# A change to a kernel

A Trainium2 kernel in raw Bass. Each change is traced through the code before it is run; then its result is given, and at the end why.

## The inputs

From the reference program:

~~~python
kernel_name = 'mk_xattn_ffn_d4_seqx_r8_df6a52'
~~~

The reference program's inputs, by name, type and shape:

~~~text
x: float32 [8, 56, 256]
ctx_2048: float32 [8, 1500, 256]
itok_BxS_0_1023: int32 [8, 56]
mask_BxS2_bk0: bool [8, 1500]
mask_BxS2_ff1: float32 [8, 1500]
L0_xattn_W_kvc: float32 [256, 64]
L0_xattn_W_dq: float32 [256, 96]
L0_xattn_W_uq: float32 [96, 2048]
L0_xattn_W_qr: float32 [96, 1024]
L0_xattn_W_uk: float32 [64, 2048]
L0_xattn_W_kr: float32 [64, 64]
L0_xattn_W_uv: float32 [64, 2048]
L0_xattn_W_o: float32 [2048, 256]
L0_ffn_W1: float32 [1024, 256]
L0_ffn_W2: float32 [256, 1024]
L1_ffn_gate_w: float32 [16, 256]
L1_ffn_expert_gate_up: float32 [16, 352, 256]
L1_ffn_expert_down: float32 [16, 256, 176]
L1_ffn_shared_gate_up: float32 [1408, 256]
L1_ffn_shared_down: float32 [256, 704]
L1_ffn_shared_gate_vec: float32 [1, 256]
L2_xattn_Wq: float32 [256, 256]
L2_xattn_bq: float32 [256]
L2_xattn_Wk: float32 [256, 256]
L2_xattn_bk: float32 [256]
L2_xattn_Wv: float32 [256, 256]
L2_xattn_bv: float32 [256]
L2_xattn_Wqf: float32 [64, 16]
L2_xattn_Wkf: float32 [64, 16]
L2_xattn_Wo: float32 [256, 256]
L2_xattn_bo: float32 [256]
L2_ffn_w_gate: float32 [704, 256]
L2_ffn_w_up: float32 [704, 256]
L2_ffn_w_down: float32 [256, 704]
L2_ffn_up_reorder_index: int32 [256]
L2_ffn_down_reorder_index: int32 [704]
L3_xattn_Wq: float32 [256, 2048]
L3_xattn_Wk: float32 [256, 2048]
L3_xattn_Wv: float32 [256, 2048]
L3_xattn_Wo: float32 [2048, 256]
L3_ffn_gate_w: float32 [256, 8]
L3_ffn_w_gate_up: float32 [8, 256, 1024]
L3_ffn_w_down: float32 [8, 512, 256]
L3_ffn_shared_gate_up: float32 [256, 1024]
L3_ffn_shared_down: float32 [512, 256]
~~~

## The kernel

This version passes the check below. Parts that the changes do not touch are left out, as marked.

~~~python
from contextlib import ExitStack
import numpy as np
import concourse.bass as bass
from concourse import mybir
F32 = mybir.dt.float32
BF16 = mybir.dt.bfloat16
I32 = mybir.dt.int32
U32 = mybir.dt.uint32
U8 = mybir.dt.uint8
ACT = mybir.ActivationFunctionType
ALU = mybir.AluOpType
AXIS = mybir.AxisListType
REDUCE = bass.bass_isa.ReduceOp
P = 128
B, S, D = 8, 56, 256
SP = 64
PAIRS = B // 2
T = B * SP
TOK = B * S
DC = D // P
# ... lines 21 to 52 left out
class Core:
# ... lines 54 to 60 left out
        self.ident = sb("ident", [P, P])
# ... lines 62 to 69 left out
        self.psum = ctx.enter_context(nc.psum_tensor("psum", [P, 8, 512], F32))
        self.stage_sems = []
        self.const_ready = self.sem("const_ready")
        self.dve_step = self.sem("dve_step")
# ... lines 74 to 119 left out
    def first_context_hi(self, act):
        act.sem_inc(self.t_hi_ready, AHEAD)
        act.wait_ge(self.memory_t_in[0], DMA)
        for c in range(DC):
            act.copy(self.t_parts[0][:, c, :], self.ctx_t[:, 0, c, :]).then_inc(self.t_hi_ready, 1)
        act.wait_ge(self.memory_w_in, 5 * DMA)
        for full, hi, _lo in self.memory_w_splits():
            act.copy(hi, full).then_inc(self.memory_w_hi, 1)
# ... lines 128 to 150 left out
    def new_norm(self, turned=True):
# ... lines 152 to 158 left out
    def row_stats(self, dve, link, a):
# ... lines 160 to 165 left out
        dve.tensor_scalar(self.var_eps[:, 2 * a:2 * a + 2], self.mean_var[:, 2 * a:2 * a + 2, 1], EPS, None,
                          ALU.add).then_inc(self.ln_stats, 1)
# ... lines 168 to 178 left out
    def keep_busy(self, pe, n, bank=5):
        for _ in range(n):
            pe.matmul(self.psum[:, bank, :], self.idle[:, 0:P], self.idle[:, :], start=True, stop=True)
# ... lines 182 to 218 left out
H, HD = 16, 128
KVC, QC, R = 64, 96, 64
WIN = 9
GQ = 14
GROUPS = S // GQ
GR = GQ * WIN
HH = H // 2
ROW0 = GQ * HH
def window_attention(core):
    nc, dram, ps = core.nc, core.dram, core.psum
    k_ln = core.new_norm()
    dve0, Z = core.dve_n, AHEAD
    scale = 1.0 / float(np.sqrt(np.float32(HD + R)))
    ctx = ExitStack()
    with ctx:
# ... lines 234 to 245 left out
        w_o = sb("w_o", [P, H, D])
# ... lines 247 to 270 left out
        vals = sb("vals", [GR, 2, GROUPS, KVC])
# ... lines 272 to 277 left out
        lat = sb("lat", [P, HH, T])
# ... lines 279 to 311 left out
        lat_ready = sem("w_lat_ready")
        out_mm = sem("w_out_mm")
# ... lines 314 to 320 left out
        def _(sp):
            sp.dma_start(core.ident[:, :], dram["c_ident"]).then_inc(core.const_ready, DMA)
# ... lines 323 to 332 left out
            for dst, src in ((w_uv_t, "w_uv_t"), (w_o, "w_o")):
                sp.dma_start(dst[:, :, :], dram[src]).then_inc(out_in, DMA)
        @block.gpsimd
        def _(pool):
# ... lines 337 to 349 left out
            pool.wait_ge(q_rot, 2 * HH)
            pool.wait_ge(q_abs, 1 + 2 * HH)
# ... lines 352 to 359 left out
        def _(pe):
# ... lines 361 to 384 left out
            for j in range(HH):
# ... lines 386 to 388 left out
                bank = 3 * (j % 2)
                pe.matmul(packed(ps[:, bank, 0:TOK]), w_abs[:, j * P:(j + 1) * P], lq, start=True, stop=True)
                for k in range(2):
                    ins = pe.matmul(packed(ps[:, bank + 1 + k, 0:TOK]), w_qr[:, k, j * P:(j + 1) * P], lq,
                                    start=True, stop=True)
                ins.then_inc(q_mm, 1)
            def value_output(a):
                if a:
                    pe.wait_ge(comp_ready, 4)
                for j in range(4 * a, 4 * a + 4):
                    for k in range(2):
                        ins = pe.matmul(ps[k * KVC:(k + 1) * KVC, 6 + j // 2 % 2, (j % 2) * D:(j % 2 + 1) * D],
                                        w_uv_t[:, j + k * HH, :], w_o[:, j + k * HH, :], start=True, stop=True)
                ins.then_inc(comp_mm, 1)
            def turn_rows(b):
# ... lines 404 to 408 left out
                for c, done in ((2, 0), (0, 1), (1, 2)):
                    if done and b >= 3:
                        pe.wait_ge(prob_t_ready, Z + 2 * (b - 3) + done)
                    for g in range(GROUPS):
                        ins = pe.transpose(ps[:, c, g * GR:(g + 1) * GR], got[:, b % 2, g, c * P:(c + 1) * P],
                                           core.ident[0:GR, 0:GR])
# ... lines 415 to 426 left out
            def turn_keys(b):
                if b >= B:
                    return
                for g in range(GROUPS):
                    ins = pe.transpose(ps[0:GR, 2, g * P:(g + 1) * P], keys[:, b % 2, g * GR:(g + 1) * GR],
                                       core.ident[:, :])
                ins.then_inc(val_mm, 1)
            def score(b):
# ... lines 435 to 439 left out
                for k in range(2):
                    for g in range(GROUPS):
                        ins = pe.matmul(ps[0:ROW0, 5 + k, g * GR:(g + 1) * GR],
                                        q_now[:, b % 2, g, k * HH:(k + 1) * HH, :].rearrange("p h q -> p (h q)"),
                                        keys[:, b % 2, g * GR:(g + 1) * GR], start=True, stop=True)
                ins.then_inc(score_mm, 1)
            def turn_probs(b):
                pe.wait_ge(normed, Z + b + 1)
                for k in range(2):
                    for g in range(GROUPS):
                        ins = pe.transpose(ps[0:GR, k, g * ROW0:(g + 1) * ROW0], prob[:, k, g * GR:(g + 1) * GR],
                                           core.ident[0:ROW0, 0:ROW0])
                    ins.then_inc(prob_turned, 1)
            def mix(b):
                pe.wait_ge(val_ready, Z + b + 1)
                pe.wait_ge(lat_ready, Z + b)
                pe.wait_ge(prob_t_ready, Z + 2 * b + 2)
                for g in range(GROUPS):
                    at = slice(g * ROW0, (g + 1) * ROW0)
                    for k in range(2):
# ... lines 460 to 471 stand in the diff
            pe.wait_ge(q_rot, 2 * HH)
            pe.wait_ge(q_abs, 1 + 2 * HH)
            turn_rows(0)
# ... lines 475 to 480 left out
            turn_keys(0)
            turn_rows(2)
            for b in range(B):
# ... lines 484 to 495 stand in the diff
        def _(act):
            load_rows(act, 0)
            for dst, src in ((w_uq_t, "w_uq_t"), (w_uk_t, "w_uk_t")):
# ... lines 499 to 503 left out
            act.copy(w_abs[:, :], ps[0:QC, 3:5, :].rearrange("p a n -> p (a n)")).then_inc(comp_ready, 1)
            act.wait_ge(q_mm, 1)
            act.copy(q_lat[:, :], ps[0:QC, 7, :]).then_inc(q_abs, 1)
            act.wait_ge(comp_mm, 2)
            act.copy(w_key[:, :, KVC:P], ps[:, 6, 0:2 * P].rearrange("p (c k) -> p c k", c=2)[:, :, 0:R]) \
                .then_inc(comp_ready, 1)
            act.copy(w_key_sw[:, :, :], ps[:, 6, 0:2 * P].rearrange("p (c k) -> p c k", c=2)[:, :, R:P]) \
                .then_inc(comp_ready, 1)
            for j in range(HH):
                act.wait_ge(q_mm, 2 + j)
                for k in range(2):
                    act.copy(q_cat[0:KVC, :, 2 * j + k, :],
                             ps[k * KVC:(k + 1) * KVC, 3 * (j % 2), 0:TOK]
                             .rearrange("p (n q) -> p n q", q=GQ)).then_inc(q_abs, 1)
            def value_output(a):
                act.wait_ge(comp_mm, 3 + a)
                act.copy(w_vo[:, 4 * a:4 * a + 4, :].rearrange("p j n -> p (j n)"),
                         ps[:, 6:8, :].rearrange("p a n -> p (a n)")).then_inc(comp_ready, 1)
            def turned_rows(b):
# ... lines 523 to 526 left out
                for c in range(2):
                    act.copy(got_t[:, c, :], ps[:, c, 0:gt]).then_inc(got_t_ready, 1)
            def latent_keys(b):
# ... lines 530 to 533 left out
                act.copy(keys[0:KVC, b % 2, :], ps[0:KVC, 3, 0:gt]).then_inc(key_latent, 1)
            def values(b):
# ... lines 536 to 539 left out
                act.copy(vals[:, b % 2, :, :],
# ... lines 541 to 551 left out
            def turned_probs(b):
                for k in range(2):
                    act.wait_ge(prob_turned, Z + 2 * b + k + 1)
                    act.wait_ge(lat_mm, Z + b)
                    act.copy(prob_t[:, k, :], ps[0:GR, k, 0:GROUPS * ROW0]).then_inc(prob_t_ready, 1)
# ... lines 557 to 571 left out
        def _(dve):
            link = InOrder(dve, core.dve_step, dve0)
            for x in (key_ready, score_sb, maxed, normed, lat_ready):
# ... lines 575 to 585 left out
            link(dve.tensor_scalar(row_f[:, :], seg_k[:, :], win_k[:, 0:1], 0.0, ALU.add, ALU.max))
            link(dve.tensor_scalar(row_c[:, :], row_f[:, :], float(LK - 1), None, ALU.min))
            dve.tensor_tensor(rows_at[:, :], row_c[:, :], seq_row[:, :], ALU.add).then_inc(rows_known, 1)
            n_g = B * GROUPS
            link(dve.tensor_tensor(kid[:, :, :], seg_r[:, :].unsqueeze(2).to_broadcast([ROW0, n_g, WIN]),
                                   win_r[:, :].unsqueeze(1).to_broadcast([ROW0, n_g, WIN]), ALU.add))
# ... lines 592 to 594 left out
            link(dve.tensor_tensor(mask[:, :, :].rearrange("p n (q w) -> p n q w", w=WIN),
                                   diag[:, :].rearrange("p (q w) -> p q w", w=WIN).unsqueeze(1)
                                   .to_broadcast([ROW0, n_g, GQ, WIN]),
                                   outside[:, :, :].unsqueeze(2).to_broadcast([ROW0, n_g, GQ, WIN]), ALU.add))
            dve.wait_ge(query_in, DMA * 2)
            for j in range(HH):
                bank = 3 * (j % 2)
                dve.wait_ge(q_mm, 2 + j)
                link(dve.tensor_tensor(packed(rope_a[:, :]), packed(ps[:, bank + 1, 0:TOK]),
                                       rope_q[:, 0:1, :].to_broadcast([P, B, S]), ALU.mult))
                link(dve.tensor_tensor(packed(rope_b[:, :]), packed(ps[:, bank + 2, 0:TOK]),
                                       rope_q[:, 1:2, :].to_broadcast([P, B, S]), ALU.mult))
                for k in range(2):
                    r = slice(k * R, (k + 1) * R)
                    dve.tensor_tensor(q_cat[KVC:P, :, 2 * j + k, :],
                                      rope_a[r, :].rearrange("p (n q) -> p n q", q=GQ),
                                      rope_b[r, :].rearrange("p (n q) -> p n q", q=GQ), ALU.add) \
# ... lines 612 to 619 left out
            def rotary_keys(b):
# ... lines 621 to 628 left out
                dve.tensor_tensor(keys[KVC:P, b % 2, :], keys[KVC:P, b % 2, :], key_sin[KVC:P, :], ALU.add) \
                    .then_inc(key_ready, 1)
            def scored(b):
# ... lines 632 to 636 left out
                dve.scalar_tensor_tensor(scores[:, b % 2, :, :], ps[0:ROW0, 5:7, 0:gt], scale,
                                         mask[:, b * GROUPS:(b + 1) * GROUPS, :].rearrange("p g r -> p (g r)")
                                         .unsqueeze(1).to_broadcast([ROW0, 2, gt]),
                                         ALU.mult, ALU.add).then_inc(score_sb, 1)
# ... lines 641 to 650 left out
            def mixed(b):
                dve.wait_ge(lat_mm, Z + b + 1)
                dst = lat[:, :, b * SP:b * SP + S].rearrange("p j (g q) -> p g j q", g=GROUPS)
                dve.tensor_copy(dst, ps[:, 7, 0:GROUPS * ROW0].rearrange("p (g j q) -> p g j q", g=GROUPS, q=GQ)) \
                    .then_inc(lat_ready, 1)
# ... lines 656 to 667 left out
            for a in range(2):
                dve.wait_ge(out_mm, a + 1)
                link(dve.tensor_tensor(core.x_rows[:, 2 * a:2 * a + 2, :].rearrange("p i d -> p (i d)"),
                                       core.x_rows[:, 2 * a:2 * a + 2, :].rearrange("p i d -> p (i d)"),
                                       ps[:, 3 + a, :], ALU.add))
# ... lines 673 to 675 left out
        core.freed = (out_mm, 2)
FF0 = 1024
FT0 = FF0 // P
# ... lines 679 to 681 left out
def lookup_ffn(core):
    nc, dram, ps = core.nc, core.dram, core.psum
# ... lines 684 to 686 left out
    with ctx:
# ... lines 688 to 690 left out
        w2 = sb("f_w2", [P, FT0, D])
        tenths = sb("f_tenths", [P, 2, TOK])
        act_t = sb("f_act_t", [P, FT0, T])
        sem = core.sem
        w1_in, w2_in, up_mm, rounded, acted, out_mm = (sem("f_" + n) for n in
                                               ("w1_in", "w2_in", "up_mm", "rounded", "acted", "out_mm"))
# ... lines 697 to 707 left out
        def _(pe):
# ... lines 709 to 711 left out
            for f in range(FT0):
                if f >= 4:
                    pe.wait_ge(rounded, f - 3)
                for c in range(DC):
# ... lines 716 to 725 stand in the diff
                if i % 2:
                    ins.then_inc(out_mm, 1)
        @block.scalar
        def _(act):
            core.ln_scalar(act, k_ln)
            for f in range(FT0):
                act.wait_ge(rounded, f + 1)
                act.activation(unpad(act_t[:, f, :]), packed(tenths[:, f % 2, :]), ACT.Gelu_apprx_tanh,
                               scale=STEP).then_inc(acted, 1)
            core.first_context_hi(act)
        @block.vector
        def _(dve):
            link = InOrder(dve, core.dve_step, dve0)
            link(dve.memset(act_t[:, :, :], 0.0))
            for f in range(FT0):
                dve.wait_ge(up_mm, f + 1)
                if f >= 2:
                    dve.wait_ge(acted, f - 1)
                t = tenths[:, f % 2, :]
                link(dve.tensor_scalar(t, ps[:, 2 + f % 4, 0:TOK], 1.0 / STEP, QMIN, ALU.mult, ALU.max))
                link(dve.tensor_scalar(t, t, QMAX, ROUND, ALU.min, ALU.add))
                dve.tensor_scalar(t, t, ROUND, None, ALU.subtract).then_inc(rounded, 1)
            core.first_context_lo(dve)
            for a in range(2):
                dve.wait_ge(out_mm, a + 1)
                rows = core.x_rows[:, 2 * a:2 * a + 2, :].rearrange("p i d -> p (i d)")
                link(dve.tensor_tensor(rows, rows, ps[:, (7, 0)[a], :], ALU.add))
# ... lines 753 to 755 left out
        core.freed = (out_mm, 2)
NH2, HD2, FD2 = 16, 16, 64
HP = NH2 // 2
# ... lines 759 to 764 left out
FG = 512
# ... lines 766 to 770 left out
def memory_attention_and_features(core):
    nc, dram, ps = core.nc, core.dram, core.psum
    k_ln = core.new_norm()
    dve0, pool0, Z = core.dve_n, core.pool_n, AHEAD
    fp8 = core.fp8_weights
    ctx = ExitStack()
    with ctx:
# ... lines 778 to 802 left out
        v_now = sb("v_now", [KP, 2, 2, HP, VW])
# ... lines 804 to 806 left out
        names = ("r_in", "mask_in", "scored", "q_staged",
                 "score_mm", "maxed", "mask_read", "exped", "turned", "turned_sb", "out_mm", "added",
                 "kt_mm", "k_hi_ready", "k_lo_ready", "v_mm", "v_sb",
                 "feat_mm", "feat_act", "key_summed", "sum_mm", "sum_sb", "sum_turned", "sum_kept")
        (r_in, mask_in, scored, q_staged,
         score_mm, maxed, mask_read, exped, turned, turned_sb, out_mm, added,
# ... lines 813 to 822 left out
        def _(sp):
# ... lines 824 to 830 left out
            with sp.Fori(1, PAIRS) as n:
# ... lines 832 to 840 left out
                sp.wait_ge(out_mm, Z + n)
# ... lines 842 to 858 left out
        def _(pe):
            for s in (score_mm, turned, out_mm, kt_mm, v_mm, feat_mm, sum_mm, sum_turned):
# ... lines 861 to 877 left out
            def turn_probs(n):
                pe.wait_ge(exped, Z + n + 1)
                pe.wait_ge(feat_act, Z + 2 * KT * (2 * n + 1) - 4)
                for u in range(3):
                    if u == 2:
                        pe.wait_ge(turned_sb, Z + 3 * n + 1)
                    for x in range(4):
                        t = 4 * u + x
                        ins = pe.transpose(ps[0:KP, u % 2, x * P:(x + 1) * P], prob[:, t * KP:(t + 1) * KP],
                                           core.ident[:, :])
                    ins.then_inc(turned, 1)
            def mix(n):
                pe.wait_ge(turned_sb, Z + 3 * n + 3)
# ... lines 891 to 895 left out
                ins.then_inc(out_mm, 1)
# ... lines 897 to 996 left out
        def _(act):
            for s in (exped, turned_sb, k_hi_ready, v_sb, feat_act, sum_sb):
                act.sem_inc(s, Z)
            def split_context(b, n, k):
                act.wait_ge(v_mm, Z + ROUNDS * b)
                act.wait_ge(t_in[k], DMA * (n + 1))
                for c in range(DC):
                    act.copy(t_hi[:, c, :], ctx_t[:, k, c, :]).then_inc(t_hi_ready, 1)
# ... lines 1005 to 1013 left out
            def rounds(b):
                for u in range(ROUNDS):
# ... lines 1016 to 1023 left out
                    for x in range(2):
                        act.wait_ge(feat_mm, Z + KT * b + 2 * u + x + 1)
                        for h in range(2):
                            act.activation(feat[:, u % 2, x, h, :], ps[0:KP, bank_of(u, 2 * x + h), :], ACT.Relu) \
# ... lines 1028 to 1030 left out
            def turned_probs(n):
                for u in range(3):
                    act.wait_ge(turned, Z + 3 * n + u + 1)
                    act.copy(prob_t[:, 4 * u:4 * u + 4, :].rearrange("p t q -> p (t q)"),
                             ps[0:KP, u % 2, :]).then_inc(turned_sb, 1)
            def keep_sums(b):
                act.wait_ge(sum_mm, Z + (ROUNDS + 1) * (b + 1))
                act.wait_ge(sum_turned, Z + b)
                act.copy(sums_sb[:, :], ps[:, 7, :]).then_inc(sum_sb, 1)
# ... lines 1040 to 1052 left out
        def _(dve):
# ... lines 1054 to 1061 left out
            def mask_scores(n):
# ... lines 1063 to 1069 left out
                dve.wait_ge(turned, Z + 3 * n)
                dve.scalar_tensor_tensor(prob[:, :].rearrange("p (m n) -> p m n", m=3), ps[:, 0:3, 0:KN],
                                         1.0 / 16.0, mask_add.rearrange("p (m n) -> p m n", m=3),
                                         ALU.mult, ALU.add).then_inc(scored, 1)
# ... lines 1074 to 1076 left out
            def add_out(n):
# ... lines 1078 to 1080 left out
                dve.wait_ge(out_mm, Z + n + 1)
                row = core.x_rows[:, n, :]
                dve.scalar_tensor_tensor(row, ps[:, 2, 0:D], inv[:, 0:1], row,
                                         ALU.mult, ALU.add).then_inc(added, 1)
# ... lines 1085 to 1112 left out
            def sequence(b, each_tile=None):
                dve.wait_ge(key_summed, Z + KT * b)
                link(dve.tensor_copy(mask_now[:, :], mask2[:, b, :]))
                for e in range(6):
                    dve.wait_ge(k_hi_ready, Z + 6 * b + e + 1)
                    at = slice((e % 3) * KN, (e % 3 + 1) * KN)
                    dve.scalar_tensor_tensor(k_lo[:, e // 3, at], ps[:, 4 + e % 3, 0:KN],
                                             b_k[:, e // 3:e // 3 + 1], k_hi[:, e // 3, at].bitcast(F32),
                                             ALU.add, ALU.subtract).then_inc(k_lo_ready, 1)
# ... lines 1122 to 1125 left out
                for u in range(ROUNDS):
# ... lines 1127 to 1132 left out
                    for x in range(2):
# ... lines 1134 to 1139 left out
                        else:
                            dve.wait_ge(key_summed, Z + KT * b + t + x)
                            dve.scalar_tensor_tensor(feat_sum[:, :, :], feat[:, u % 2, x, :, :],
                                                     mask_now[:, t + x:t + x + 1], feat_sum[:, :, :],
                                                     ALU.mult, ALU.add).then_inc(key_summed, 1)
# ... lines 1145 to 1154 left out
                elif n + 1 < PAIRS:
                    mask_scores(n + 1)
            for a in range(2):
                core.norm_rows(dve, k_ln + 1, a)
# ... lines 1159 to 1164 stand in the diff
    dve0 = core.dve_n
    ctx = ExitStack()
    with ctx:
        def sb(name, shape, dt=F32):
            return ctx.enter_context(nc.sbuf_tensor("l_" + name, shape, dt))
        w_q = sb("w_q", [P, DC, D])
        w_o = sb("w_o", [P, DC, D])
        w_qf = sb("w_qf", [P, FG])
# ... lines 1173 to 1175 left out
        q_t = sb("q_t", [P, 2, T])
        feat_t = sb("feat_t", [P, HP, T])
        den = sb("den", [P, PAIRS, NH2])
        vals = sb("vals", [P, PAIRS, D])
        bias = sb("bias", [P, PAIRS, D])
        vals_t = sb("vals_t", [P, DC, T])
        sem = core.sem
        wq_in, w_in, q_mm, q_sb, feat_mm, feat_even, feat_odd, att_mm, divided, turned, turned_sb, out_mm = (sem("l_" + n) for n in (
            "wq_in", "weights_in", "q_mm", "q_sb", "feat_mm", "feat_even", "feat_odd", "att_mm", "divided", "turned", "turned_sb",
            "out_mm"))
        loads = ((w_qf[:, :], "l_w_qf"), (w_o[:, :, :], "l_w_o"))
# ... lines 1187 to 1198 left out
        @block.gpsimd
        def _(pool):
            core.ln_pool(pool, k_ln)
# ... lines 1202 to 1208 stand in the diff
            for g in range(2):
                for c in range(DC):
                    ins = pe.matmul(ps[:, 2 + g, :], w_q[:, c, g * P:(g + 1) * P], core.xn_cols[:, c, :],
                                    start=(c == 0), stop=(c == DC - 1))
                ins.then_inc(q_mm, 1)
            pe.wait_ge(w_in, n_in)
            for p in range(HP):
# ... lines 1216 to 1247 stand in the diff
            core.ln_scalar(act, k_ln)
            act.wait_ge(wq_in, 2 * DMA)
            for g in range(2):
                act.wait_ge(q_mm, g + 1)
                act.activation(q_t[:, g, :], ps[:, 2 + g, :], ACT.Identity, bias=b_q[:, g:g + 1]) \
# ... lines 1253 to 1262 stand in the diff
            link = InOrder(dve, core.dve_step, dve0)
# ... lines 1264 to 1270 stand in the diff
                row = vals[:, i, :].rearrange("p (h e) -> p h e", e=HD2)
                bias_row = bias[:, i, :].rearrange("p (h e) -> p h e", e=HD2)
                each = den[:, i, :].rearrange("p (h k) -> p h k", k=2)
                link(dve.tensor_copy(each, got[:, :, 2 * HD2:BW]))
                link(dve.tensor_tensor(bias_row, b_v[:, :].rearrange("p (h e) -> p h e", e=HD2),
                                       den[:, i, :].unsqueeze(2).to_broadcast([P, NH2, HD2]), ALU.mult))
                link(dve.tensor_tensor(vals[:, i, :].rearrange("p (h e) -> p h e", h=HP),
                                       bias[:, i, :].rearrange("p (h e) -> p h e", h=HP),
                                       got[:, :, 0:2 * HD2], ALU.add))
                link(dve.tensor_scalar(den[:, i, :], den[:, i, :], 1e-8, None, ALU.add))
                link(dve.reciprocal(den[:, i, :], den[:, i, :]))
                dve.tensor_tensor(row, row, den[:, i, :].unsqueeze(2).to_broadcast([P, NH2, HD2]),
                                  ALU.mult).then_inc(divided, 1)
            for i in range(PAIRS):
                link(dve.tensor_tensor(core.x_rows[:, i, :], core.x_rows[:, i, :], b_o[:, :], ALU.add))
# ... lines 1286 to 1292 stand in the diff
                    link(dve.tensor_reduce(core.row_peak[:, 0:2], core.xn_rows[:, 0:2, :], AXIS.X, ALU.max,
                                           apply_absolute_value=True))
                core.norm_rows(dve, k_ln + 1, a)
            core.dve_n = link.n
        core.freed = (out_mm, 2)
# ... lines 1298 to 1308 left out
class Fp8Weights:
    def __init__(self, core, ctx):
        def sb(name, shape, dt=F32):
            return ctx.enter_context(core.nc.sbuf_tensor("q_" + name, shape, dt))
        self.core = core
        self.order = sb("order", [P, FT2], I32)
        self.rows = sb("w_rows", [P, 2, FT2, D])
# ... lines 1316 to 1322 left out
        core = self.core
        sp.dma_start(self.order[:, :], core.dram["q_order"]).then_inc(core.fp8_order_in, DMA)
        sp.dma_start(self.down[:, :, :], core.dram["q_w_down"]).then_inc(core.fp8_down_in, DMA)
    def gather(self, pool):
        core = self.core
        pool.wait_ge(core.fp8_order_in, DMA)
        for k, src in enumerate(("q_w_gate", "q_w_up")):
            for f in range(FT2):
                pool.indirect_dma_start(self.rows[:, k, f, :], None, core.dram[src],
                                        bass.IndirectOffsetOnAxis(ap=self.order[:, f:f + 1], axis=0)) \
                    .then_inc(core.fp8_rows_in, DMA)
    def tile(self, n):
        if n < 2 * FT2:
            return self.rows[:, n // FT2, n % FT2, :], self.rows_hi[:, n // FT2, n % FT2, :]
# ... lines 1337 to 1347 left out
    def round(self, pool, link, n):
        core = self.core
# ... lines 1350 to 1353 left out
        link(pool.tensor_tensor(w, w, unit, ALU.add))
# ... lines 1355 to 1358 left out
def quantised_ffn(core):
    nc, dram, ps = core.nc, core.dram, core.psum
    k_ln = core.new_norm(turned=False)
    dve0, pool0 = core.dve_n, core.pool_n
    ctx = ExitStack()
    with ctx:
# ... lines 1365 to 1367 left out
        w_parts = (fp8.rows_hi[:, :, :, :].bitcast(F32), fp8.rows[:, :, :, :])
# ... lines 1369 to 1390 left out
        (w_turned, w_cols_ready, peak_known, peak_all, x_quant, x_turned,
         x_cols_ready, up_mm, silued, hid_ready, peak2_known, peak2_all, hid_quant,
         scales_known, scaled_once, hid_scaled, hid_turned, hid_cols_ready,
         out_mm, row_scales) = (sem("q_" + n) for n in (
            "w_turned", "w_cols_ready", "peak_known", "peak_all",
            "x_quant", "x_turned", "x_cols_ready", "up_mm", "silued", "hid_ready", "peak2_known", "peak2_all",
            "hid_quant", "scales_known", "scaled_once", "hid_scaled", "hid_turned", "hid_cols_ready", "out_mm", "row_scales"))
# ... lines 1398 to 1405 left out
        def _(pe):
            def peaks_by_row(bank, known, turned):
                pe.wait_ge(known, 1)
                pe.transpose(ps[:, bank, 0:P], spread[:, :], core.ident[:, :]).then_inc(turned, 1)
            n = 0
            pe.wait_ge(core.fp8_rounded, FP8_TILES)
            for k in range(2):
                for f in range(FT2):
                    if n >= 6:
                        pe.wait_ge(w_cols_ready, n - 5)
                    for m, part in enumerate(w_parts):
                        for c in range(DC):
                            ins = pe.transpose(ps[:, 2 + n % 6, m * D + c * P:m * D + (c + 1) * P],
                                               part[:, k, f, c * P:(c + 1) * P], core.ident[:, :])
                    ins.then_inc(w_turned, 1)
                    n += 1
            for f in range(FT2):
# ... lines 1423 to 1426 left out
                for m, part in enumerate(wd_parts):
                    for c in range(DC):
                        ins = pe.transpose(ps[0:w, 2 + n % 6, m * D + c * P:m * D + (c + 1) * P],
# ... lines 1430 to 1436 stand in the diff
                    for c in range(DC):
                        ins = pe.transpose(ps[:, h, (2 * c + i % 2) * P:(2 * c + i % 2 + 1) * P],
                                           xq[:, i, c * P:(c + 1) * P], core.ident[:, :])
# ... lines 1440 to 1442 left out
            for i in range(PAIRS):
# ... lines 1444 to 1453 left out
                                                xq_cols[:, c, i * P:(i + 1) * P],
                                                w_cols[:, m, k, c, a * half:(a + 1) * half],
                                                start=(c == 0 and m == 0), stop=(c == DC - 1 and m == 1))
# ... lines 1457 to 1463 stand in the diff
                    pe.wait_ge(hid_cols_ready, 2 * (i - 1))
                for f in range(FT2):
                    w = min(P, FF2 - f * P)
                    ins = pe.transpose(ps[0:w, 2 * (i % 2) + f // 4, (f % 4) * P:(f % 4 + 1) * P],
                                       hid[:, i, f * P:f * P + w], core.ident[:, :])
                ins.then_inc(hid_turned, 1)
            turn_hid(0)
            for i in range(PAIRS):
# ... lines 1472 to 1474 left out
                for f in range(FT2):
                    w = min(P, FF2 - f * P)
                    for m in range(2):
                        ins = pe.matmul(ps[:, 6 + i // 2, (i % 2) * D:(i % 2 + 1) * D], hid_cols[0:w, i % 2, f, :],
                                        wd_cols[0:w, m, f, :], start=(f == 0 and m == 0),
# ... lines 1480 to 1486 stand in the diff
            for k in range(2):
                for f in range(FT2):
                    act.wait_ge(w_turned, n + 1)
                    act.copy(w_cols[:, :, k, :, f * P:(f + 1) * P],
# ... lines 1491 to 1493 left out
            for f in range(FT2):
                w = min(P, FF2 - f * P)
                act.wait_ge(w_turned, n + 1)
                act.copy(wd_cols[0:w, :, f, :], ps[0:w, 2 + n % 6, :].rearrange("p (m d) -> p m d", m=2)) \
                    .then_inc(w_cols_ready, 1)
                n += 1
            for h in range(2):
                act.wait_ge(x_turned, h + 1)
                act.copy(xq_cols[:, :, 2 * h * P:(2 * h + 2) * P],
# ... lines 1503 to 1518 left out
            for i in range(PAIRS):
# ... lines 1520 to 1523 left out
                act.copy(hid_cols[:, i % 2, 0:4, :].rearrange("p f n -> p (f n)"), ps[:, b, :]) \
                    .then_inc(hid_cols_ready, 1)
                act.copy(hid_cols[:, i % 2, 4, :], ps[:, b + 1, 0:P]).then_inc(core.act_step, 1)
                act.copy(hid_cols[0:FF2 % P, i % 2, 5, :], ps[0:FF2 % P, b + 1, P:2 * P]) \
                    .then_inc(hid_cols_ready, 1)
        @block.vector
        def _(dve):
# ... lines 1531 to 1535 left out
            def global_scale(rows_peak, g, known, turned, bank):
                link(dve.tensor_reduce(g[:, 0:1], rows_peak[:, :], AXIS.X, ALU.max))
                dve.tensor_copy(spread[:, :], g[:, 0:1].to_broadcast([P, P])).then_inc(known, 1)
                dve.wait_ge(turned, 1)
                link(dve.tensor_reduce(g[:, 1:2], ps[:, bank, 0:P], AXIS.X, ALU.max))
# ... lines 1541 to 1547 left out
            for h in range(2):
                rows = slice(2 * h, 2 * h + 2)
# ... lines 1550 to 1553 left out
                exponents(xq[:, rows, :], x_unit[:, rows, :])
                link(dve.tensor_tensor(xq[:, rows, :], xq[:, rows, :], x_unit[:, rows, :], ALU.add))
# ... lines 1556 to 1573 left out
            for i in range(PAIRS):
# ... lines 1575 to 1580 left out
                link(dve.tensor_tensor(hid[:, i, :], hid[:, i, :], unit[:, :], ALU.add))
# ... lines 1582 to 1584 left out
            for i in range(PAIRS):
                dve.wait_ge(out_mm, i // 2 + 1)
                row = core.x_rows[:, i, :]
                ins = dve.scalar_tensor_tensor(row, ps[:, 6 + i // 2, (i % 2) * D:(i % 2 + 1) * D],
                                               hid_scale[:, i:i + 1], row, ALU.mult, ALU.add)
# ... lines 1590 to 1594 left out
        core.freed = (out_mm, 2)
RT = H * S // P
WS = 4
def full_attention(core):
    nc, dram, ps = core.nc, core.dram, core.psum
    k_ln = core.new_norm()
    dve0, Z = core.dve_n, AHEAD
    ctx = ExitStack()
    with ctx:
# ... lines 1604 to 1634 left out
        names = ("first_in", "raw_in", "t_hi_ready", "t_lo_ready", "r_hi_ready", "r_lo_ready", "head_mm",
                 "x_lo_ready", "w_hi_ready", "w_lo_ready", "head_hi_ready", "head_lo_ready",
                 "fold_mm", "fold_sb", "q_staged", "q_hi_ready", "q_lo_ready", "score_mm", "maxed", "exped", "turned",
                 "p_hi_ready", "p_lo_ready", "mix_mm", "mix_sb", "mix_turned", "mix_kept", "v_mm", "v_hi_ready", "v_lo_ready", "mixed_hi_ready", "mixed_lo_ready",
                 "out_mm", "half_mm",
                 "cleared")
        (first_in, raw_in, t_hi_ready, t_lo_ready, r_hi_ready, r_lo_ready, head_mm,
         x_lo_ready, w_hi_ready, w_lo_ready, head_hi_ready, head_lo_ready,
         fold_mm, fold_sb, q_staged, q_hi_ready, q_lo_ready, score_mm, maxed, exped, turned,
         p_hi_ready, p_lo_ready, mix_mm, mix_sb, mix_turned, mix_kept, v_mm, v_hi_ready, v_lo_ready, mixed_hi_ready, mixed_lo_ready,
         out_mm, half_mm,
# ... lines 1646 to 1705 left out
            with pool.Fori(1, PAIRS) as i:
                for x in range(2 * RT):
                    stage(i, x)
        @block.tensor
# ... lines 1710 to 1718 stand in the diff
                pe.wait_ge(head_lo_ready, Z + n - 1)
                for c in range(DC):
                    for m, (wt, x) in enumerate(split(w_parts, x_parts)):
                        ins = pe.matmul(packed(ps[:, 2 + s % 2, 0:TOK]), wt[:, s, c * P:(c + 1) * P],
# ... lines 1723 to 1756 left out
            def turn_mixed(n, x):
                pe.wait_ge(mix_sb, Z + n + 1)
                for c in range(DC):
                    ins = pe.transpose(ps[:, 6 + x % 2, D + c * P:D + (c + 1) * P],
                                       mixed[:, x % 2, c * P:(c + 1) * P], core.ident[:, :])
# ... lines 1762 to 1773 left out
            def turn_probs(n, x):
                pe.wait_ge(exped, Z + n + 1)
                for u in range(3):
                    for y in range(4):
                        t = 4 * u + y
                        ins = pe.transpose(ps[0:KP, 3 * (x % 2) + u, y * P:(y + 1) * P],
                                           prob[:, x % 2, t * KP:(t + 1) * KP], core.ident[:, :])
                    ins.then_inc(turned, 1)
# ... lines 1782 to 1822 left out
            def output(n, s):
                pe.wait_ge(v_lo_ready, Z + n + 1)
                pe.wait_ge(w_lo_ready, Z + H + n + 1)
                for t in range(PAIRS):
                    for v, wt in split(head_parts, w_parts):
                        ins = pe.matmul(ps[:, t // 2, (t % 2) * D:(t % 2 + 1) * D],
                                        v[:, s % 2, t * P:(t + 1) * P], wt[:, s, D:2 * D],
                                        start=False, stop=False, skip_group_check=True)
                    if t == 1:
                        ins.then_inc(half_mm, 1)
                ins.then_inc(out_mm, 1)
            for n in range(H):
                value(n, n % WS)
# ... lines 1836 to 1842 stand in the diff
                      mix_kept):
                act.sem_inc(x, Z - 2 if x is t_hi_ready else Z)
            def split_turned(b, s, c):
                act.wait_ge(raw_in, DMA * 2 * b)
                act.wait_ge(score_mm, Z + RT * (b - 1))
                act.copy(t_hi[:, s, c, :], raw_t[:, c, :]).then_inc(t_hi_ready, 1)
            def split_quarter(k):
                act.wait_ge(first_in, DMA * WS)
                part = slice(k % 2 * LK // 2, (k % 2 + 1) * LK // 2)
                act.copy(t_hi[:, 0, k // 2, part], raw_t[:, k // 2, part]).then_inc(t_hi_ready, 1)
            def split_rows(b, u):
                act.wait_ge(raw_in, DMA * (2 * b + 1))
                act.wait_ge(mix_mm, Z + 3 * (RT * b - 1) + u + 1)
                act.copy(r_hi[:, 4 * u:4 * u + 4, :], raw_r[:, 4 * u:4 * u + 4, :]).then_inc(r_hi_ready, 1)
            def split_weights(n, i, s):
                act.wait_ge(w_in[s], DMA * (i + 1))
                act.wait_ge(fold_mm, Z + n - WS + 1)
                act.copy(w_hi[:, s, :], w[:, s, :]).then_inc(w_hi_ready, 1)
            split_weights(0, 0, 0)
            core.ln_scalar(act, k_ln, x_hi)
            def queries(n, s):
                act.wait_ge(head_mm, Z + n + 1)
                act.wait_ge(fold_mm, Z + n - 1)
                act.copy(head_hi[:, s % 2, 0:TOK], ps[:, 2 + s % 2, 0:TOK]).then_inc(head_hi_ready, 1)
            def split_queries(n, x):
                act.wait_ge(q_staged, Z + n + 1)
                act.wait_ge(score_mm, Z + n - 1)
                act.copy(q_hi[:, x % 2, :, :], q_tile[:, x % 2, :, :]).then_inc(q_hi_ready, 1)
# ... lines 1871 to 1886 left out
            def exp(n, x):
                act.wait_ge(maxed, Z + n + 1)
                act.wait_ge(turned, Z + 3 * (n - 1))
# ... lines 1890 to 1893 left out
            def keep_mixed(i, x, n):
                act.wait_ge(mix_turned, Z + n + 1)
                act.copy(query_tile(i, x), ps[:, 6 + x % 2, D:2 * D].rearrange("p (c n) -> p c n", c=DC)) \
                    .then_inc(mix_kept, 1)
            def attention(i, first=False, last=False):
                for x in range(2 * RT):
                    n = i * 2 * RT + x
                    b, r = x // RT, x % RT
                    for u in range(3):
                        act.wait_ge(turned, Z + 3 * n + u + 1)
                        act.wait_ge(mix_mm, Z + 3 * n + u - 2)
                        act.copy(p_hi[:, 4 * u:4 * u + 4, :].rearrange("p t n -> p (t n)"),
# ... lines 1906 to 1928 left out
            def split_outputs(n):
                s = n % WS
                act.wait_ge(w_in[s], DMA * (turns + n // WS + 1))
                act.wait_ge(out_mm, Z + n - WS + 1)
                act.copy(w_hi[:, s, :], w[:, s, :]).then_inc(w_hi_ready, 1)
                act.wait_ge(mix_kept, Z + B * RT)
                act.wait_ge(v_mm, Z + n - 1)
                act.copy(mixed_hi[:, s % 2, :, :].rearrange("p c (b q) -> p c b q", b=B),
# ... lines 1937 to 1939 left out
            for n in range(H):
                act.wait_ge(v_mm, Z + n + 1)
                act.wait_ge(out_mm, Z + n - 1)
                act.copy(unpad(head_hi[:, n % 2, :]), packed(ps[:, 2 + n % 2, 0:TOK])).then_inc(v_hi_ready, 1)
# ... lines 1944 to 1946 left out
        def _(dve):
# ... lines 1948 to 2077 left out
            for a, done in enumerate((half_mm, out_mm)):
                dve.wait_ge(done, (Z if a else 0) + H)
                rows = core.x_rows[:, 2 * a:2 * a + 2, :].rearrange("p i d -> p (i d)")
                link(dve.tensor_tensor(rows, rows, ps[:, a, :], ALU.add))
# ... lines 2082 to 2085 left out
        core.freed = (out_mm, Z + H)
# ... lines 2087 to 2089 left out
def moe(core, tag, experts, top_k, tiles, shared_gate, per_owner, more_stages):
    nc, dram, ps = core.nc, core.dram, core.psum
# ... lines 2092 to 2094 left out
    nl = experts + int(shared_gate)
    ctx = ExitStack()
    with ctx:
# ... lines 2098 to 2101 left out
        before = sb("before", [P, experts, experts])
# ... lines 2103 to 2150 left out
        def _(pool):
            core.ln_pool(pool, k_ln)
            if shared_gate:
# ... lines 2154 to 2159 left out
        def _(pe):
# ... lines 2161 to 2195 left out
            def turn_out():
                for c in range(DC):
                    pe.wait_ge(cols_sb, c + 1)
                    for t in range(PAIRS):
                        ins = pe.transpose(ps[:, 2 + t // 2, t % 2 * D + c * P:t % 2 * D + (c + 1) * P],
                                           out_cols[:, c, t * P:(t + 1) * P], core.ident[:, :])
# ... lines 2202 to 2208 left out
            for t in range(PAIRS):
                ins = pe.transpose(ps[0:ne, 7, t * P:(t + 1) * P], combine[:, t, :], core.ident[:, :])
# ... lines 2211 to 2218 left out
            with hinted_loop(pe, 1, turns) as i:
                for s in range(SLOTS):
                    n = i * SLOTS + s
                    up(n, s)
                    if s % per_owner == 0:
                        owner(n, s)
# ... lines 2225 to 2232 stand in the diff
            for c in range(DC):
                act.wait_ge(core.ln_cols, core.cols_ready(k_ln))
                act.copy(x_hi[:, c, :], core.xn_cols[:, c, :]).then_inc(x_hi_ready, 1)
            def split_weights(n, i, s):
# ... lines 2237 to 2239 left out
                act.copy(w_hi[:, s, :], w[:, s, :]).then_inc(w_hi_ready, 1)
# ... lines 2241 to 2245 left out
            if shared_gate:
# ... lines 2247 to 2252 left out
            def hidden(n, s, first=False):
# ... lines 2254 to 2256 left out
                act.copy(hid_hi[:, s % 2, :], hid[:, s % 2, :]).then_inc(hid_hi_ready, 1)
# ... lines 2258 to 2262 left out
            act.copy(comb[0:ne, :], ps[0:ne, 7, :]).then_inc(comb_hi_ready, 1)
# ... lines 2264 to 2281 left out
            act.copy(unpad(out_cols[:, 0, :]), packed(ps[:, 0, 0:TOK])).then_inc(cols_sb, 1)
        @block.vector
        def _(dve):
# ... lines 2285 to 2315 left out
            link(dve.tensor_reduce(rank[:, :, :], g4, AXIS.X, ALU.add))
# ... lines 2317 to 2319 left out
            link(dve.tensor_reduce(total[:, :], prob[:, :, :], AXIS.X, ALU.add))
            link(dve.reciprocal(total[:, :], total[:, :]))
            if shared_gate:
                dve.wait_ge(exped, 2)
                link(dve.tensor_scalar(sig[:, :], sig[:, :], 1.0, None, ALU.add))
# ... lines 2325 to 2358 left out
            for a in range(2):
                dve.wait_ge(out_turned, a + 1)
                rows = core.x_rows[:, 2 * a:2 * a + 2, :].rearrange("p i d -> p (i d)")
                link(dve.tensor_tensor(rows, rows, ps[:, 2 + a, :], ALU.add))
# ... lines 2363 to 2368 left out
        core.freed = (out_turned, 2)
# ... lines 2370 to 2373 left out
def moe_1(core):
    moe(core, "m1_", E1, K1, TILES1, shared_gate=True, per_owner=1, more_stages=True)
def moe_3(core):
    moe(core, "m3_", E3, K3, TILES3, shared_gate=False, per_owner=SLOTS, more_stages=False)
# ... lines 2378 to 2386 left out
def layouts(a):
# ... lines 2388 to 2390 left out
    out["seg_r"] = np.tile(seg.transpose(2, 0, 1).reshape(GQ, B * GROUPS), (HH, 1))
# ... lines 2392 to 2395 left out
    own = np.tile(np.arange(GQ), HH)[:, None] == np.repeat(np.arange(GQ), WIN)[None, :]
# ... lines 2397 to 2475 left out
        core = Core(nc, ctx, dram)
# ... lines 2477 to 2505 left out
~~~

## The check

Each version is built for the chip and then run in the instruction-level simulator with its race detector on. The run must end, and the outputs must be finite and agree with the reference within bounds. A version can fail by a data race, a semaphore race, a deadlock, NaN or inf, wrong values, a read of memory that it has not written, or a refusal by the build. The simulator fills memory that was never written with NaN and refuses most reads of bytes that still belong to an earlier tile.

## Change 1, to the kernel above

~~~diff
--- before.py
+++ after.py
@@ -460,12 +460,13 @@
                         ins = pe.matmul(ps[k * KVC:(k + 1) * KVC, 7, at], vals[:, b % 2, g, :], prob_t[:, k, at],
                                         start=True, stop=True)
                 ins.then_inc(lat_mm, 1)
-            def output(i):
-                pe.wait_ge(lat_ready, Z + 2 * i + 2)
-                for j in range(HH):
+            def output(i, heads=range(HH)):
+                if heads[0] == 0:
+                    pe.wait_ge(lat_ready, Z + 2 * i + 2)
+                for j in heads:
                     ins = pe.matmul(ps[:, 3 + i // 2, (i % 2) * D:(i % 2 + 1) * D], lat[:, j, i * P:(i + 1) * P],
                                     w_vo[:, j, :], start=(j == 0), stop=(j == HH - 1))
-                if i % 2:
+                if i % 2 and heads[-1] == HH - 1:
                     ins.then_inc(out_mm, 1)
             pe.wait_ge(out_in, DMA * 2)
             value_output(0)
@@ -484,12 +485,15 @@
                 score(b + 1)
                 project(b + 2)
                 turn_keys(b + 1)
-                if b >= B - 2:
-                    output(b - (B - 2))
+                if b == B - 2:
+                    output(0, range(HH - 4))
                 if b == B - 1:
-                    output(2)
+                    output(1)
+                    output(2, range(HH - 4))
                 turn_probs(b)
                 turn_rows(b + 3)
+                if b >= B - 2:
+                    output((0, 2)[b - (B - 2)], range(HH - 4, HH))
                 mix(b)
             output(3)
         @block.scalar
@@ -716,10 +720,11 @@
                     ins = pe.matmul(packed(ps[:, 2 + f % 4, 0:TOK]), w1[:, c, f * P:(f + 1) * P], core.tok(c),
                                     start=(c == 0), stop=(c == DC - 1))
                 ins.then_inc(up_mm, 1)
-            pe.wait_ge(acted, FT0)
             pe.wait_ge(w2_in, DMA)
             for i in range(PAIRS):
                 for f in range(FT0):
+                    if i == 0:
+                        pe.wait_ge(acted, f + 1)
                     ins = pe.matmul(ps[:, (7, 0)[i // 2], (i % 2) * D:(i % 2 + 1) * D],
                                     act_t[:, f, i * P:(i + 1) * P], w2[:, f, :],
                                     start=(f == 0), stop=(f == FT0 - 1))
@@ -1159,6 +1164,7 @@
             keep_kv(B - 1)
             core.dve_n = link.n
         core.freed = (sum_turned, Z + B)
+FEAT_BANK = (0, 4, 5, 6, 7, 1, 2, 3)
 def linear_attention(core):
     nc, dram, ps = core.nc, core.dram, core.psum
     k_ln = core.new_norm()
@@ -1202,7 +1208,6 @@
         @block.tensor
         def _(pe):
             pe.wait_ge(core.retired, 1)
-            core.keep_busy(pe, 11)
             core.ln_tensor(pe, k_ln)
             pe.wait_ge(core.ln_cols, core.cols_ready(k_ln))
             pe.wait_ge(wq_in, 2 * DMA)
@@ -1216,32 +1221,31 @@
                 if p % 4 == 0:
                     pe.wait_ge(q_sb, p // 4 + 1)
                 r = slice((p % 4) * QUAD, (p % 4 + 1) * QUAD)
-                pe.matmul(ps[:, (4 + p) % 8, :], w_qf[r, (p % 4) * P:(p % 4 + 1) * P], q_t[r, p // 4, :],
+                pe.matmul(ps[:, FEAT_BANK[p], :], w_qf[r, (p % 4) * P:(p % 4 + 1) * P], q_t[r, p // 4, :],
                           start=True, stop=True).then_inc(feat_mm, 1)
-            pe.wait_ge(feat_even, HP // 2)
-            pe.wait_ge(feat_odd, HP // 2)
             for b in range(B):
                 for p in range(HP):
+                    if b == 0:
+                        pe.wait_ge(feat_odd if p % 2 else feat_even, p // 2 + 1)
                     ins = pe.matmul(ps[(b % 2) * SP:(b % 2 + 1) * SP, b // 2, p * BW:(p + 1) * BW],
                                     feat_t[:, p, b * SP:(b + 1) * SP], core.kv_sums[:, b, p, :],
                                     start=True, stop=True)
                 if b % 2:
                     ins.then_inc(att_mm, 1)
-            for i in range(PAIRS):
-                pe.wait_ge(divided, i + 1)
-                for c in range(DC):
-                    ins = pe.transpose(ps[:, 4 + c, i * P:(i + 1) * P], vals[:, i, c * P:(c + 1) * P],
-                                       core.ident[:, :])
-            ins.then_inc(turned, 1)
-            pe.wait_ge(turned_sb, DC)
-            for i in range(PAIRS):
-                for c in range(DC):
-                    ins = pe.matmul(ps[:, i // 2, (i % 2) * D:(i % 2 + 1) * D],
-                                    vals_t[:, c, i * P:(i + 1) * P], w_o[:, c, :],
-                                    start=(c == 0), stop=(c == DC - 1))
-                if i % 2:
-                    ins.then_inc(out_mm, 1)
-            core.keep_busy(pe, 8)
+            for a in range(2):
+                for i in (2 * a, 2 * a + 1):
+                    pe.wait_ge(divided, i + 1)
+                    for c in range(DC):
+                        ins = pe.transpose(ps[:, 4 + a, (2 * c + i % 2) * P:(2 * c + i % 2 + 1) * P],
+                                           vals[:, i, c * P:(c + 1) * P], core.ident[:, :])
+                ins.then_inc(turned, 1)
+                pe.wait_ge(turned_sb, a + 1)
+                for i in (2 * a, 2 * a + 1):
+                    for c in range(DC):
+                        ins = pe.matmul(ps[:, 6 + a, (i % 2) * D:(i % 2 + 1) * D],
+                                        vals_t[:, c, i * P:(i + 1) * P], w_o[:, c, :],
+                                        start=(c == 0), stop=(c == DC - 1))
+                ins.then_inc(out_mm, 1)
         @block.scalar
         def _(act):
             act.wait_ge(core.retired, 1)
@@ -1253,10 +1257,11 @@
                     .then_inc(q_sb, 1)
             for p in range(0, HP, 2):
                 act.wait_ge(feat_mm, p + 1)
-                act.activation(feat_t[:, p, :], ps[:, (4 + p) % 8, :], ACT.Relu).then_inc(feat_even, 1)
-            act.wait_ge(turned, 1)
-            for c in range(DC):
-                act.copy(vals_t[:, c, :], ps[:, 4 + c, :]).then_inc(turned_sb, 1)
+                act.activation(feat_t[:, p, :], ps[:, FEAT_BANK[p], :], ACT.Relu).then_inc(feat_even, 1)
+            for a in range(2):
+                act.wait_ge(turned, a + 1)
+                act.copy(vals_t[:, :, 2 * a * P:(2 * a + 2) * P],
+                         ps[:, 4 + a, :].rearrange("p (c n) -> p c n", c=DC)).then_inc(turned_sb, 1)
         @block.vector
         def _(dve):
             dve.wait_ge(core.retired, 1)
@@ -1264,7 +1269,7 @@
             dve.wait_ge(w_in, n_in)
             for p in range(1, HP, 2):
                 dve.wait_ge(feat_mm, p + 1)
-                dve.tensor_scalar(feat_t[:, p, :], ps[:, (4 + p) % 8, :], 0.0, None, ALU.max).then_inc(feat_odd, 1)
+                dve.tensor_scalar(feat_t[:, p, :], ps[:, FEAT_BANK[p], :], 0.0, None, ALU.max).then_inc(feat_odd, 1)
             for i in range(PAIRS):
                 dve.wait_ge(att_mm, i + 1)
                 got = ps[:, i, 0:HP * BW].rearrange("p (h w) -> p h w", w=BW)
@@ -1286,7 +1291,7 @@
             for a in range(2):
                 dve.wait_ge(out_mm, a + 1)
                 rows = core.x_rows[:, 2 * a:2 * a + 2, :].rearrange("p i d -> p (i d)")
-                link(dve.tensor_tensor(rows, rows, ps[:, a, :], ALU.add))
+                link(dve.tensor_tensor(rows, rows, ps[:, 6 + a, :], ALU.add))
                 core.row_stats(dve, link, a)
                 if a:
                     dve.wait_ge(core.ln_rows, PAIRS * (k_ln + 1) + 2)
@@ -1430,7 +1435,6 @@
                                            part[:, c, f * P:f * P + w], core.ident[:, :])
                 ins.then_inc(w_turned, 1)
                 n += 1
-            core.keep_busy(pe, 2, bank=0)
             def turn_x(h):
                 for i in (2 * h, 2 * h + 1):
                     pe.wait_ge(x_quant, i + 1)
@@ -1457,7 +1461,6 @@
                 ins.then_inc(up_mm, 1)
             pe.wait_ge(hid_ready, PAIRS)
             peaks_by_row(2, peak2_known, peak2_all)
-            core.keep_busy(pe, 22)
             def turn_hid(i):
                 pe.wait_ge(hid_quant, i + 1)
                 if i >= 2:
@@ -1480,7 +1483,6 @@
                                         stop=(f == FT2 - 1 and m == 1))
                 if i % 2:
                     ins.then_inc(out_mm, 1)
-            core.keep_busy(pe, 8)
         @block.scalar
         def _(act):
             n = 0
@@ -1710,9 +1712,7 @@
         def _(pe):
             for x in (head_mm, fold_mm, score_mm, turned, mix_mm, mix_turned, v_mm, out_mm):
                 pe.sem_inc(x, Z)
-            core.keep_busy(pe, 12)
             core.ln_tensor(pe, k_ln)
-            core.keep_busy(pe, 10)
             pe.wait_ge(x_lo_ready, Z + 2)
             def head(n, s):
                 pe.wait_ge(w_lo_ready, Z + n + 1)
@@ -1836,7 +1836,6 @@
                 if n:
                     output(n - 1, (n - 1) % WS)
             output(H - 1, WS - 1)
-            core.keep_busy(pe, 14)
         @block.scalar
         def _(act):
             for x in (w_hi_ready, head_hi_ready, v_hi_ready, exped, q_hi_ready, t_hi_ready, r_hi_ready, p_hi_ready,
@@ -2225,8 +2224,6 @@
                     down(n - 1, (s - 1) % SLOTS)
             down(tiles - 1, SLOTS - 1, last=True)
             turn_out()
-            if shared_gate:
-                core.keep_busy(pe, 8)
         @block.scalar
         def _(act):
             core.ln_scalar(act, k_ln)
~~~

### Trace

1. The diff, hunk by hunk.
- Window attention: `output(i, heads)` is split. Heads 0..3 of pairs 0 and 2 go before `turn_probs`, heads 4..7 after `turn_rows`. Banks 3 and 4, `lat_ready`, `out_mm`.
- `lookup_ffn`: one wait `acted >= FT0` becomes `acted >= f + 1` in the i = 0 pass. Banks 7 and 0.
- `FEAT_BANK = (0, 4, 5, 6, 7, 1, 2, 3)` replaces `(4 + p) % 8` on PE, ACT and DVE.
- Linear attention PE: per-feature waits at b = 0; transposes in two halves into banks 4 and 5; outputs in banks 6 and 7; `turned` and `turned_sb` stepped per half.
- ACT and DVE follow: `vals_t` copied in halves, DVE reads bank `6 + a`.
- `keep_busy` calls removed in linear, quantised, full attention and moe.

2. Window heads. At b = 6, `output(0, range(4))` has `heads[0] == 0`, waits `lat_ready >= Z + 2`, and issues j = 0..3 into bank 3, columns 0:256, with start at j = 0. Then `turn_probs(6)` writes banks 0 and 1 and `turn_rows(9)` runs. Then j = 4..7 follow with stop at j = 7. Does anything clear bank 3's bits in between? `turn_probs` targets banks 0 and 1, and the printed part of `turn_rows` targets banks 2, 0 and 1. The zero region is one bank, so the sum survives.

At b = 7, `output(1)` starts in bank 3, columns 256:512, which clears the bits of the whole bank. Pair 0 finished at b = 6, so nothing still accumulates there. `output(2, range(4))` opens bank 4, `turn_probs(7)` intervenes, and `(0, 2)[1] = 2` finishes it before `mix(7)`. `output(3)` starts after that. No two groups in one bank are open at once.

3. Window counts. `if i % 2 and heads[-1] == HH - 1` fires for i = 1 and i = 3, giving `out_mm` 1 and 2. The first comes after both halves of bank 3; the second after both of bank 4. DVE waits `a + 1` and reads `3 + a`. The second parts skip `lat_ready`, but their first parts already waited on the same queue. `lat_ready >= Z + 6` at b = 7 needs `mixed(5)`, whose `mix(5)` was issued earlier. No cycle.

4. Lookup FFN. For i = 0, f = 0 the wait is `acted >= 1`; for f = 7 it is 8. ACT increments once per `act_t[:, f, :]` in f order, so each matmul reads a finished tile. The DVE memset precedes `rounded`, which precedes `acted`, so padding is ordered too. Passes i = 1..3 follow the wait for 8. Up results sit in banks 2..5, outputs in 7 and 0, so an early start does not meet the Gelu chain. Closed.

5. Features. `q_mm` puts queries in banks 2 and 3; ACT reads them and increments `q_sb`. p = 0 uses bank 0, p = 1..4 use 4..7, p = 5 uses 1, p = 6 and 7 use 2 and 3. Does p = 6 overwrite an unread query bank? At p = 4 PE waits `q_sb >= 2`, which follows both reads. Closed. ACT reads even p from 0, 5, 7, 2; DVE reads odd p from 4, 6, 1, 3; both use the same table.

6. Attention products at b = 0. p = 0 waits `feat_even >= 1` and writes bank 0, whose only feature tile is p = 0, just read by ACT. p = 1 waits `feat_odd >= 1`; p = 6 waits `feat_even >= 4`; p = 7 waits `feat_odd >= 4`. So all features are evacuated before b = 1, and banks 1..3 are first written at b = 2. `core.kv_sums[:, 0]` at p = 0 was formerly read after a PE wait on `feat_odd`. Now the order comes from `core.retired` and the norm; the last `keep_kv` printed is for B - 1, and b = 7 is read only after `feat_odd >= 4`, which follows it on DVE. What raises `retired` is left out.

7. Transposes. For a = 0, i = 0, 1 write bank 4 at columns `(2c + i % 2) * 128`: 0, 256, then 128, 384. ACT views the bank as `(c n)` with n = 256 and writes `vals_t[:, c, 0:256]`. Index `c * 256 + (i % 2) * 128` agrees. a = 1 uses bank 5 and columns 256:512. `turned` reaches 1 and 2, `turned_sb` 1 and 2, and the waits are `a + 1`. Banks 4 and 5 held features 1 and 2, already read. ACT reads bank 4 while PE is held on `turned_sb >= 1`. Closed.

8. Outputs. Bank 6 takes i = 0 and 1, bank 7 i = 2 and 3; each group finishes c = 1 before the next start clears bits. `out_mm` steps per half, and DVE reads `6 + a`. DVE raises all four `divided` before its first `out_mm` wait, so there is no cycle.

9. Next stage. The quantised FFN writes weight transposes to `ps[:, 2 + n % 6, ...]`, so n = 4 and 5 reach banks 6 and 7, with no `w_cols_ready` wait below n = 6. Could they overrun the DVE reads of linear's outputs? Formerly those sat in 0 and 1. The printed gate is `pe.wait_ge(core.fp8_rounded, FP8_TILES)`. The Trainium skill's PSUM page says same-bank, same-quadrant accesses by two engines raise a collision, so an unordered pair would be a failure.

10. What orders that gate. `round(self, pool, link, n)` is GpSimd work, and quantised_ffn takes `pool0`, which suggests linked Pool work there. The Pool block is left out. The old `core.keep_busy(pe, 2, bank=0)`, after the weight transposes, wrote bank 0, which DVE formerly read for a = 0; ACT's weight copies carry no printed DVE dependency. That version was free of races, so some wait before it follows that DVE read: either `fp8_rounded` or one in left-out lines 1423 to 1426. If it is the former and covers both halves, banks 6 and 7 are safe; if the latter, n = 4 and n = 5 race. This stays open.

11. Removed `keep_busy` calls. They carry no increments and no one reads their results. In full attention `output` uses `start=False` on banks 0 and 1; the removed fillers there use default bank 5. The quantised filler set bits in bank 0, but the later `turn_x(0)` transposes go there anyway. Removal leaves no wait unmet.

12. Weighing. The split groups, per-feature waits and half transposes close on printed lines. The riskiest new access is the DVE read of banks 6 and 7 against the next stage's early transposes. The line that would close it is `pe.wait_ge(core.fp8_rounded, FP8_TILES)`, supported only indirectly by the former bank 0 filler. A pass is slightly favoured; a PSUM data race is the clear alternative.

Verdict before the run: it passes the check (chance of passing: 56 in 100).

### Result

The version failed with a data race.

~~~text
PsumBankConflict: PSUM bank conflict (core 0): PE WRITE(psum) and the earlier DVE READ(psum) both use PSUM bank 6, partitions 0-31, and nothing orders them: the earlier instruction is DVE instruction #662 and engine PE is only synchronized with DVE instructions through #657.
Prior Instruction I-7583 : DVE TensorTensor wait:S[l_out_mm]>=1 out=[dt.float32@x_rows_set:[[1024, 128], [1, 512]]] in=[dt.float32@x_rows_set:[[1024, 128], [1, 512]], dt.float32@psum_set+3072:[[4096, 128], [1, 512]]] op=AluOpType.add  update:S[dve_step]++1
Current Instruction I-7632 :  PE Matmult out=[dt.float32@psum_set+3072:[[4096, 128], [1, 128]]] in=[dt.float32@ident_set:[[128, 128], [1, 128]], dt.float32@q_w_rows_hi_set+1024:[[3072, 128], [1, 128]]] start_tensor_calc=True stop_tensor_calc=True is_transpose=True tile_size=(128, 128) tile_position=(0, 0) 
~~~

## Trying a fix

Steps 9 and 10 found it: I-7632 (offset 3072, weight offset 1024, hence n = 4) meets DVE #662 in bank 6, and PE is ordered only through #657. Outputs must avoid the early transposes' banks 2..7; banks 0 and 1 do, curing bank 7 too, without a new wait.

~~~diff
--- before.py
+++ after.py
@@ -1243,5 +1243,5 @@
                 for i in (2 * a, 2 * a + 1):
                     for c in range(DC):
-                        ins = pe.matmul(ps[:, 6 + a, (i % 2) * D:(i % 2 + 1) * D],
+                        ins = pe.matmul(ps[:, a, (i % 2) * D:(i % 2 + 1) * D],
                                         vals_t[:, c, i * P:(i + 1) * P], w_o[:, c, :],
                                         start=(c == 0), stop=(c == DC - 1))
@@ -1292,5 +1292,5 @@
                 dve.wait_ge(out_mm, a + 1)
                 rows = core.x_rows[:, 2 * a:2 * a + 2, :].rearrange("p i d -> p (i d)")
-                link(dve.tensor_tensor(rows, rows, ps[:, 6 + a, :], ALU.add))
+                link(dve.tensor_tensor(rows, rows, ps[:, a, :], ALU.add))
                 core.row_stats(dve, link, a)
                 if a:
~~~

The early transposes never touch banks 0 and 1. Within linear attention, `divided >= 2` precedes the first output and follows the DVE reads of banks 0 and 1, while rows 2 and 3 are in banks 2 and 3. Later, `turn_x` waits for `x_quant`, likely raised by DVE after the output reads. Counts stay as they were. A second fault hidden in a later stage is the main risk, and a small one. Chance of passing: 93 in 100.

The patched version passed the check.

The run confirms that with the outputs back in banks 0 and 1 every check passes; the patched version was not run on a chip. The patch cures the fault. It adds no wait and gives up only the move to banks 6 and 7, while the half-by-half order stays. "Outputs must avoid" is too strong: a wait on the DVE adds before the transposes would also order them. That DVE raises `x_quant` rests on left-out lines.

## Why change 1 failed

The rule is from the PSUM page of the Trainium skill: two engines that use one bank and quadrant need an order between them. Before the change the final adds read banks 0 and 1, which no weight transpose touches.

A chip is exposed: per that page, a write meeting a read raises `PSUM_COLLISION` and spoils the read, and an early transpose would overwrite the outputs. Whether the timings meet was not run.

The trace in hindsight. Steps 9 and 10 reached the exact pair, then left it open. The false lean is in step 12, which takes the old filler as indirect support for `fp8_rounded`. Step 10 had left two branches: "some wait before it follows that DVE read: either `fp8_rounded` or one in left-out lines". The filler `core.keep_busy(pe, 2, bank=0)` stood after all the weight transposes, so its safety says nothing about n = 4, for which `fp8_rounded` is the only printed wait. What ordered that old bank 0 filler is not printed.

The printed code pointed the other way. `round` works on gathered weights, and `gather` waits on `fp8_order_in`; no printed line of either names `x_rows` or a DVE result, though part of `round` is left out. So nothing printed makes the Pool work follow DVE's tail. The last DVE signal that PE takes in linear attention is `divided`, ahead of the add.

Step 8 holds for the order within the stage, and step 9 rightly went on to the banks' next writer. By the same code n = 5 against the bank 7 read was unordered too, though the run stopped before it could show this; the patched version has neither pair.

To carry over. When a change moves a stage's last PSUM results to other banks, find the next stage's first access to those banks by an engine other than the reader, and check that a wait before it follows the final read. A wait on independent weight preparation does not order it after that read.
